# A change to a kernel

A Trainium2 kernel in Tile. Each change is traced through the code before it is run; then its result is given, and at the end why.

## The inputs

From the reference program:

~~~python
kernel_name = 'mk_adj_resnorm_d2_adj_256_4a4ca0'
~~~

The reference program's inputs, by name, type and shape:

~~~text
x: float32 [64, 256, 256]
adj: float32 [64, 256, 256]
L0_gnn_W: float32 [256, 256]
L0_gnn_b: float32 [256]
L0_gnn_alpha: float32 [1]
L1_gnn_w_se: float32 [3, 256]
L1_gnn_b_se: float32 [3]
L1_gnn_conv1_w: float32 [256, 256, 1]
L1_gnn_bn1_g: float32 [256]
L1_gnn_bn1_b: float32 [256]
L1_gnn_bn1_m: float32 [256]
L1_gnn_bn1_v: float32 [256]
L1_gnn_conv2_w: float32 [256, 256, 17]
L1_gnn_bn2_g: float32 [256]
L1_gnn_bn2_b: float32 [256]
L1_gnn_bn2_m: float32 [256]
L1_gnn_bn2_v: float32 [256]
L1_gnn_w_msg: float32 [256, 256]
L1_gnn_b_msg: float32 [256]
L1_gnn_w_ih: float32 [768, 512]
L1_gnn_b_ih: float32 [768]
L1_gnn_w_hh: float32 [768, 256]
L1_gnn_b_hh: float32 [768]
~~~

## The kernel

This version passes the check below.

~~~python
import math
from contextlib import ExitStack
import concourse.bass as bass
import concourse.tile as tile
from concourse import mybir
from concourse.masks import make_identity
from concourse._compat import with_exitstack
F32 = mybir.dt.float32
AF = mybir.ActivationFunctionType
ALU = mybir.AluOpType
AX = mybir.AxisListType
P = 128
LN_EPS = 1e-5
BN_EPS = 1e-5
MIN_ALPHA = 1e-10
def bcast_rows(v, n, rows=P):
    return bass.AP(tensor=v.tensor, offset=v.offset, ap=[[0, rows], [1, n]])
@with_exitstack
def kernel_body(
    ctx: ExitStack,
    tc: tile.TileContext,
    x: bass.AP,
    adj: bass.AP,
    w0T: bass.AP,
    b0: bass.AP,
    alpha: bass.AP,
    w_seT: bass.AP,
    b_se: bass.AP,
    conv1T: bass.AP,
    bn1_g: bass.AP,
    bn1_b: bass.AP,
    bn1_m: bass.AP,
    bn1_v: bass.AP,
    conv2T: bass.AP,
    bn2_g: bass.AP,
    bn2_b: bass.AP,
    bn2_m: bass.AP,
    bn2_v: bass.AP,
    w_msgT: bass.AP,
    b_msg: bass.AP,
    w_ihT: bass.AP,
    b_ih: bass.AP,
    w_hhT: bass.AP,
    b_hh: bass.AP,
    out: bass.AP,
):
    nc = tc.nc
    B, N, D = x.shape
    TAPS = conv2T.shape[1]
    PAD = TAPS // 2
    NSE = w_seT.shape[1]
    NCH = N // P
    DCH = D // P
    FL, NT = 48, 32
    GT = N // NT
    Q = P // GT
    NQ = B // Q
    assert N == 256 and D == 256 and B % Q == 0 and TAPS == FL - NT + 1 and FL == 3 * NT // 2
    const = ctx.enter_context(tc.tile_pool(name="const", bufs=1))
    dram = ctx.enter_context(tc.tile_pool(name="dram", bufs=1, space=bass.MemoryType.DRAM))
    ps = ctx.enter_context(tc.tile_pool(name="ps", bufs=4, space=bass.MemoryType.PSUM))
    psacc = ctx.enter_context(tc.tile_pool(name="psacc", bufs=4, space=bass.MemoryType.PSUM))
    loads = ctx.enter_context(tc.tile_pool(name="loads", bufs=2))
    work = ctx.enter_context(tc.tile_pool(name="work", bufs=2))
    freq = ctx.enter_context(tc.tile_pool(name="freq", bufs=1))
    small = ctx.enter_context(tc.tile_pool(name="small", bufs=4))
    def bank(name):
        return ps.tile([P, 512], F32, tag="bank", name=name)
    def accbank(name):
        return psacc.tile([P, 512], F32, tag="acc", name=name)
    marks = []
    def mark(op):
        marks.append(op.ins)
    xin, ain = {}, {}
    def load(g):
        if g >= B:
            return
        ain[g] = loads.tile([P, NCH, N], F32, name="adj_t")
        nc.sync.dma_start(ain[g], adj[g].rearrange("(c p) m -> p c m", p=P))
        xin[g] = loads.tile([P, NCH, D], F32, name="x_t")
        nc.sync.dma_start(xin[g], x[g].rearrange("(c p) f -> p c f", p=P))
    w0 = const.tile([P, DCH, D], F32)
    b0_t = const.tile([P, D], F32)
    wc1 = const.tile([P, DCH, D + NSE], F32)
    bc1 = const.tile([P, D + NSE], F32)
    wmsg = const.tile([P, DCH, D], F32)
    bmsg_t = const.tile([P, D], F32)
    alpha_t = const.tile([P, 1], F32)
    vectors = const.tile([16, P], F32, name="bn_in")
    neg_half = const.tile([P, 4], F32)
    nc.vector.memset(neg_half, -0.5)
    load(0)
    nc.scalar.dma_start(alpha_t, bcast_rows(alpha, 1))
    nc.scalar.copy(bc1[:, :4], neg_half)
    for i, a in enumerate((bn1_g, bn2_g, bn1_b, bn2_b, bn1_m, bn2_m, bn1_v, bn2_v)):
        (nc.sync if i % 2 else nc.scalar).dma_start(vectors[2 * i : 2 * i + 2], a.rearrange("(c p) -> c p", p=P))
    nc.scalar.dma_start(w0, w0T.rearrange("(k p) o -> p k o", p=P))
    load(1)
    nc.sync.dma_start(b0_t, bcast_rows(b0, D))
    nc.sync.dma_start(wc1[:, :, :D], conv1T.rearrange("(k p) o -> p k o", p=P))
    nc.sync.dma_start(wc1[:, :, D:], w_seT.rearrange("(k p) o -> p k o", p=P))
    nc.sync.dma_start(bc1[:, D:], bcast_rows(b_se, NSE))
    ident = const.tile([P, P], F32)
    make_identity(nc, ident)
    nc.vector.tensor_scalar(alpha_t, alpha_t, MIN_ALPHA, None, op0=ALU.max)
    scols = const.tile([P, NCH, P], F32, name="scols")
    nc.gpsimd.memset(scols, 0.0)
    for c in (NSE, 32 + NSE):
        nc.gpsimd.memset(scols[:, :, c : c + 1], 1.0)
    HALF = 3 * DCH // 2
    wrz = const.tile([P, 7, HALF, D], F32)
    B11, B21, B22, T1, T2, T3, T4 = range(7)
    wn = const.tile([P, 3 * DCH, D], F32)
    brz_t = const.tile([P, 2, D], F32)
    bn_t = const.tile([P, 2, D], F32)
    bn2_bias = const.tile([P, DCH], F32)
    def batch_norms(pool):
        scale = pool.tile([P, D], F32, name="scale")
        p = bank("p_bn")
        nc.tensor.transpose(p[:, :16], vectors, ident[:16, :16])
        cols = pool.tile([P, 4, 4], F32, name="bn")
        nc.vector.tensor_copy(cols.rearrange("p i n -> p (i n)"), p[:, :16])
        g, b, m, v = (cols[:, i, :] for i in range(4))
        nc.vector.tensor_scalar(v, v, BN_EPS, None, op0=ALU.add)
        nc.gpsimd.tensor_tensor(v, v, neg_half, op=ALU.pow)
        nc.vector.tensor_mul(g, g, v)
        nc.vector.tensor_mul(m, m, g)
        nc.vector.tensor_sub(b, b, m)
        nc.vector.tensor_copy(bn2_bias, b[:, 2:4])
        ones = pool.tile([P, P], F32, name="ones")
        nc.vector.memset(ones, 1.0)
        rows = [bank("p_norm") for _ in range(2)]
        for i, col in enumerate((g[:, 0:1], g[:, 1:2], b[:, 0:1], b[:, 1:2], g[:, 2:3], g[:, 3:4])):
            diagonal = pool.tile([P, P], F32, name="diagonal", bufs=2)
            nc.vector.tensor_scalar(diagonal, ident, col, None, op0=ALU.mult)
            nc.tensor.matmul(rows[i // 4][:, i % 4 * P : (i % 4 + 1) * P], ones, diagonal, start=True, stop=True)
        nc.scalar.activation(scale, rows[1][:, :D], AF.Copy, scale=2.0 / FL)
        nc.vector.tensor_mul(
            wc1[:, :, :D], wc1[:, :, :D], rows[0][:, :D].unsqueeze(1).to_broadcast([P, DCH, D])
        )
        nc.vector.tensor_copy(bc1[:, :D], rows[0][:, D:])
        yield scale
    FREQ = tuple(3 * k for k in (-4, 2, -6, 1, 5, -7, -3)) + tuple(3 * k + 1 for k in (*range(8), *range(-8, 0)))
    NF = len(FREQ)
    RE = (1, 4, 6, 8, 9, 10, 11) + tuple(range(16, 32))
    IM = (3, 5, 7, 12, 13, 14, 15) + tuple(range(32, 48))
    NU = NF + 1
    GC = 5
    GW = 52
    NPARTS = 13
    KT = GC * TAPS
    TR = 16
    ud = [dram.tile([NU * GC, GW, D], F32, name=f"ud{i}") for i in range(3)]
    fwd = const.tile([P, GT // 2 + 2, FL], F32)
    DFT_W = {}
    def tables(pool):
        period = pool.tile([1, 25 * FL], F32, name="period")
        for k in range(FL):
            nc.vector.memset(period[:, k::FL], math.cos(2 * math.pi * k / FL))
        def wave(f, sine, n):
            first = 0 if not sine else (3 * FL // 4 if f > 0 else FL // 4)
            return period[:, first : first + abs(f) * (n - 1) + 1 : abs(f)]
        fwd_row = pool.tile([1, FL, FL], F32, name="fwd_row")
        w_row = pool.tile([1, TAPS, 2, NU], F32, name="w_row")
        nc.gpsimd.memset(fwd, 0.0)
        for r in range(2):
            nc.vector.memset(fwd_row[:, :, 2 * r], 1.0)
        nc.vector.memset(fwd_row[:, 1::2, 2], -1.0)
        for n, f in enumerate(FREQ):
            if f < 0 or f % 3 == 0:
                nc.vector.tensor_copy(fwd_row[:, :, RE[n]], wave(f, False, FL))
                nc.vector.tensor_copy(fwd_row[:, :, IM[n]], wave(-f, True, FL))
        parts = fwd_row[:, :, 16:].rearrange("p t (h n) -> p t h n", h=2)
        nc.vector.tensor_copy(parts[:, 0::2, :, :8], parts[:, 0::2, :, 8:])
        nc.vector.tensor_scalar(parts[:, 1::2, :, :8], parts[:, 1::2, :, 8:], -1.0, None, op0=ALU.mult)
        with tc.issue_after(DIAGONAL[0]):
            for r in range(2):
                nc.vector.memset(w_row[:, :, r, NF], (0.5, 1.0)[r])
            nc.vector.memset(w_row[:, 1::2, 1, NF], 0.0)
            for n0, n1 in ((0, 1), (1, 2), (2, 3), (3, 7), (7, NF)):
                nc.vector.tensor_copy(w_row[:, :, 0, n0:n1], fwd_row[:, :TAPS, RE[n0] : RE[n0] + n1 - n0])
            for n0, n1 in ((0, 1), (1, 2), (2, 3), (3, 7), (7, NF)):
                nc.vector.tensor_scalar(
                    w_row[:, :, 1, n0:n1], fwd_row[:, :TAPS, IM[n0] : IM[n0] + n1 - n0], -1.0, None, op0=ALU.mult
                )
        for j in range(GT // 2 + 2):
            first = NT * (j - 1) - PAD
            lo, hi = max(first, 0), min(first + FL, P)
            nc.sync.dma_start(fwd[lo:hi, j, :], fwd_row[:, lo - first : hi - first])
        wt = pool.tile([KT, 2 * NU], F32, name="wt")
        row = w_row.rearrange("p t h n -> p t (h n)")
        for c in range(GC):
            nc.sync.dma_start(wt[c * TR : (c + 1) * TR], row[:, :TR])
            nc.sync.dma_start(wt[GC * TR + c : GC * TR + c + 1], row[:, TR])
        mask = pool.tile([KT, GC], F32, name="mask")
        dft_w = DFT_W[0] = pool.tile([KT, 2, NU, GC], F32, name="dft_w")
        nc.vector.tensor_reduce(
            mask, ident[:KT, : GC * TR].rearrange("p (c t) -> p c t", c=GC), AX.X, ALU.add
        )
        nc.vector.tensor_add(mask, mask, ident[:KT, GC * TR : KT])
        nc.vector.tensor_mul(
            dft_w.rearrange("p h n c -> p (h n) c"), wt.unsqueeze(2).to_broadcast([KT, 2 * NU, GC]),
            mask.unsqueeze(1).to_broadcast([KT, 2 * NU, GC]),
        )
    TAPS_OF = {}
    def load_taps(pool, n):
        if n == NPARTS:
            return
        ng = GW // NPARTS
        tp = TAPS_OF[n] = pool.tile([KT, ng, D], F32, name="taps", bufs=2)
        def taps(c, t, count, step):
            channel = min(c * GW + n * ng, D - ng)
            return bass.AP(
                tensor=conv2T.tensor, offset=conv2T.offset + (channel * TAPS + t) * D,
                ap=[[step * D, count], [TAPS * D, ng], [1, D]],
            )
        for c in range(GC):
            nc.sync.dma_start(tp[c * TR : (c + 1) * TR], taps(c, 0, TR, 1))
        nc.sync.dma_start(tp[GC * TR : KT - 1], taps(0, TR, GC - 1, GW * TAPS))
        nc.sync.dma_start(tp[KT - 1 :], taps(GC - 1, TR, 1, 1))
    def weights(pool, n, scale):
        ng = GW // NPARTS
        load_taps(pool, n + 1)
        tp = TAPS_OF.pop(n)
        nc.vector.tensor_mul(tp, tp, scale[:KT].unsqueeze(1).to_broadcast([KT, ng, D]))
        m = NU * GC
        us = [pool.tile([m, ng, D], F32, name=f"u_set{i}", bufs=2) for i in range(4)]
        for i in range(2):
            for j in range(0, ng, 2):
                p = accbank("p_u").rearrange("p (g o) -> p g o", g=2)
                for h in range(2):
                    nc.tensor.matmul(
                        p[:m, h], DFT_W[0][:, i].rearrange("p n c -> p (n c)"), tp[:, j + h], start=True, stop=True
                    )
                nc.scalar.copy(us[i][:, j : j + 2], p[:m])
            if i == 1:
                nc.vector.tensor_sub(us[3], us[1], us[0])
                nc.gpsimd.tensor_tensor(us[2], us[0], us[1], op=ALU.add)
                for d, u in zip(ud, (us[0], us[3], us[2])):
                    nc.gpsimd.dma_start(d[:, n * ng : (n + 1) * ng], u)
            yield
    def layernorm(y, engine, eps=LN_EPS):
        chunks = range(y.shape[1])
        st = small.tile([P, NCH, nc.vector.BN_STATS_DIM], F32, name="ln_st")
        mv = small.tile([P, NCH, nc.vector.BN_AGGR_DIM], F32, name="ln_mv")
        rs = small.tile([P, NCH], F32, name="ln_rs")
        for c in chunks:
            nc.vector.bn_stats(st[:, c, :], y[:, c, :])
            nc.vector.bn_aggr(mv[:, c, :], st[:, c, :])
        nc.vector.tensor_scalar(rs[:, : len(chunks)], mv[:, : len(chunks), 1], eps, None, op0=ALU.add)
        nc.gpsimd.tensor_tensor(rs[:, : len(chunks)], rs[:, : len(chunks)], neg_half[:, : len(chunks)], op=ALU.pow)
        if engine is nc.vector:
            for c in chunks:
                nc.vector.tensor_scalar(
                    y[:, c, :], y[:, c, :], mv[:, c, 0:1], rs[:, c : c + 1], op0=ALU.subtract, op1=ALU.mult
                )
        else:
            mr = small.tile([P, NCH], F32, name="ln_mr")
            nc.vector.scalar_tensor_tensor(mr[:, : len(chunks)], mv[:, : len(chunks), 0], -1.0, rs[:, : len(chunks)], op0=ALU.mult, op1=ALU.mult)
            for c in chunks:
                nc.scalar.activation(
                    y[:, c, :], y[:, c, :], AF.Identity, bias=mr[:, c : c + 1], scale=rs[:, c : c + 1]
                )
    xc_d = [dram.tile([Q, N, D], F32, name=f"xc_d{q}") for q in range(NQ)]
    x1_d = [dram.tile([Q, N, D], F32, name=f"x1_d{q}") for q in range(NQ)]
    xn_d = [dram.tile([P, 2 * DCH, N], F32, name=f"xn_d{g}") for g in range(B)]
    ADJT, X1, X_SCALED, DIAGONAL = {}, {}, {}, {}
    def layer0(g):
        a_t, x_t = ain.pop(g), xin.pop(g)
        adjT = work.tile([P, NCH, 3, P], F32, name="adjT", bufs=3)
        ADJT[g] = adjT
        deg = small.tile([P, NCH], F32, name="deg")
        def degrees():
            for c in range(NCH):
                nc.scalar.activation(
                    adjT[:, c, 0:2, :].rearrange("p n q -> p (n q)"), a_t[:, c, :], AF.Copy,
                    accum_out=deg[:, c : c + 1],
                )
        if g == 1:
            with tc.issue_after(X_SCALED[0]):
                degrees()
        else:
            degrees()
        nc.vector.scalar_tensor_tensor(deg, deg, 0.0, deg, op0=ALU.is_equal, op1=ALU.add)
        dis = small.tile([P, NCH], F32, name="dis")
        nc.gpsimd.tensor_tensor(dis, deg, neg_half[:, :NCH], op=ALU.pow)
        adeg = small.tile([P, NCH], F32, name="adeg")
        nc.vector.tensor_scalar(adeg, deg, alpha_t, None, op0=ALU.mult)
        p = bank("p_adjT").rearrange("p (c n) -> p c n", c=NCH)
        for mc in range(NCH):
            for c in range(NCH):
                nc.tensor.transpose(p[:, mc, c * P : (c + 1) * P], a_t[:, c, mc * P : (mc + 1) * P], ident)
        copied = nc.scalar.copy(adjT[:, :, 0:3:2, :], p.rearrange("p c (n q) -> p c n q", q=P))
        for mc in range(NCH):
            DIAGONAL[g] = nc.vector.scalar_tensor_tensor(
                adjT[:, mc, 1, :], ident, adeg[:, mc : mc + 1], adjT[:, mc, 2 * mc, :],
                op0=ALU.mult, op1=ALU.add,
            ).ins
        x1 = work.tile([P, NCH, D], F32, name="x1")
        X1[g] = x1
        with tc.issue_after(copied.ins) if g < 2 else ExitStack():
            for c in range(NCH):
                X_SCALED[g] = nc.scalar.activation(x1[:, c, :], x_t[:, c, :], AF.Copy, scale=dis[:, c : c + 1]).ins
        nc.gpsimd.tensor_tensor(x_t, x_t, b0_t.unsqueeze(1).to_broadcast([P, NCH, D]), op=ALU.add)
        yield
        hT = work.tile([P, DCH, N], F32, name="hT", bufs=1)
        p = bank("p_hT").rearrange("p (k n) -> p k n", k=DCH)
        for k in range(DCH):
            for mc in range(NCH):
                nc.tensor.matmul(
                    p[:, k, :], x1[:, mc, k * P : (k + 1) * P],
                    adjT[:, mc, 1 - mc : 3 - mc, :].rearrange("p n q -> p (n q)"),
                    start=mc == 0, stop=mc == NCH - 1,
                )
        nc.scalar.copy(hT, p)
        yield
        p = bank("p_out0").rearrange("p (c o) -> p c o", c=NCH)
        for c in range(NCH):
            for k in range(DCH):
                nc.tensor.matmul(
                    p[:, c, :], hT[:, k, c * P : (c + 1) * P], w0[:, k, :], start=k == 0, stop=k == DCH - 1
                )
        for c in range(NCH):
            mark(
                nc.vector.scalar_tensor_tensor(
                    x1[:, c, :], p[:, c, :], dis[:, c : c + 1], x_t[:, c, :], op0=ALU.mult, op1=ALU.add
                )
            )
        layernorm(x1, nc.scalar)
        nc.scalar.dma_start(x1_d[g // Q][g % Q].rearrange("(c p) d -> p c d", p=P), x1)
        yield
    def layer1(g, V, place):
        x1, adjT = X1.pop(g), ADJT.pop(g)
        xn = work.tile([P, 2 * DCH, N], F32, name="xn")
        x1T = xn[:, :DCH]
        p = bank("p_x1T").rearrange("p (k n) -> p k n", k=DCH)
        for k in range(DCH):
            for c in range(NCH):
                nc.tensor.transpose(p[:, k, c * P : (c + 1) * P], x1[:, c, k * P : (k + 1) * P], ident)
        nc.scalar.copy(x1T, p)
        yield
        h = work.tile([P, NCH, D + NSE], F32, name="h", bufs=1)
        for c in range(NCH):
            p = bank("p_conv1")[:, : D + NSE]
            for k in range(DCH):
                nc.tensor.matmul(
                    p, x1T[:, k, c * P : (c + 1) * P], wc1[:, k, :], start=k == 0, stop=k == DCH - 1
                )
            mark(nc.vector.tensor_tensor(h[:, c, :], p, bc1, op=ALU.add))
        nc.scalar.activation(h[:, :, :D], h[:, :, :D], AF.Relu)
        s3 = h[:, :, D:]
        cols = scols.rearrange("p c (q r) -> p c q r", r=32)
        nc.vector.tensor_copy(cols[:, :, :, :NSE], s3.unsqueeze(2).to_broadcast([P, NCH, 4, NSE]))
        sq3 = small.tile([P, NCH, NSE], F32, name="sq3")
        nc.vector.scalar_tensor_tensor(sq3, s3, -1.0, s3, op0=ALU.mult, op1=ALU.mult)
        nsq = small.tile([P, NCH], F32, name="nsq")
        nc.vector.tensor_reduce(nsq, sq3, AX.X, ALU.add)
        nc.vector.tensor_scalar(
            cols[:, :, 2:4, NSE], nsq.unsqueeze(2).to_broadcast([P, NCH, 2]), 0.5, None, op0=ALU.mult
        )
        yield
        msg = work.tile([P, NCH, D], F32, name="msg", bufs=1)
        p = bank("p_msg").rearrange("p (c d) -> p c d", c=NCH)
        for c in range(NCH):
            for k in range(DCH):
                nc.tensor.matmul(
                    p[:, c, :], x1T[:, k, c * P : (c + 1) * P], wmsg[:, k, :], start=k == 0, stop=k == DCH - 1
                )
        mark(nc.vector.tensor_tensor(msg, p, bmsg_t.unsqueeze(1).to_broadcast([P, NCH, D]), op=ALU.add))
        nc.scalar.activation(msg, msg, AF.Relu)
        yield
        mid = GT // 2
        for k in range(DCH):
            p = bank("p_dft")
            for c, t0, t1 in ((0, 0, mid + 1), (1, mid - 1, GT)):
                first = t0 + 1 - c * mid
                nc.tensor.matmul(
                    p[:, t0 * FL : t1 * FL], h[:, c, k * P : (k + 1) * P],
                    fwd[:, first : first + t1 - t0, :].rearrange("p t f -> p (t f)"),
                    start=c == 0, stop=True, skip_group_check=c == 1,
                )
            nc.scalar.copy(
                V[:, :, k, place * GT : (place + 1) * GT],
                p[:, : GT * FL].rearrange("p (t f) -> p f t", f=FL),
            )
        yield
        p = bank("p_rows")
        for c in range(NCH):
            nc.tensor.transpose(p[:, c * P : (c + 1) * P], scols[:, c, :], ident)
        dl = work.tile([64, N], F32, name="dist_l", bufs=1)
        nc.scalar.copy(dl, p[0:64, :N])
        dr = work.tile([64, N], F32, name="dist_r", bufs=1)
        nc.vector.tensor_copy(dr, p[64:P, :N])
        yield
        aT = work.tile([P, NCH, 2, P], F32, name="aT", bufs=1)
        for c in range(NCH):
            rows = slice(32 * c, 32 * c + 32)
            p = bank("p_dist")[:, :N]
            nc.tensor.matmul(p, dl[rows, c * P : (c + 1) * P], dr[rows, :], start=True, stop=True)
            nc.scalar.activation(aT[:, c].rearrange("p n q -> p (n q)"), p, AF.Exp, bias=nsq[:, c : c + 1], scale=2.0)
        mark(nc.vector.tensor_mul(aT, aT, adjT[:, :, 0:3:2, :]))
        yield
        p = bank("p_nmp").rearrange("p (k n) -> p k n", k=DCH)
        for k in range(DCH):
            for mc in range(NCH):
                nc.tensor.matmul(
                    p[:, k, :], msg[:, mc, k * P : (k + 1) * P], aT[:, mc].rearrange("p n q -> p (n q)"),
                    start=mc == 0, stop=mc == NCH - 1,
                )
        nc.scalar.copy(xn[:, DCH:], p)
        nc.scalar.dma_start(xn_d[g], xn)
        yield
    VM = freq.tile([P, FL, D], F32, name="VM")
    V, M = VM.rearrange("p f (k q) -> p f k q", k=DCH), VM
    def load_u(n, i):
        u = ustream.tile([P, DCH, D], F32, name="u")
        nc.sync.dma_start(
            u, ud[i][n * GC : (n + 1) * GC].rearrange("c g o -> (c g) o")[:D].rearrange("(k p) o -> p k o", p=P)
        )
        return u
    def product(p, j, v, u):
        for k in range(DCH):
            nc.tensor.matmul(p[:, j * D : (j + 1) * D], v[:, k, :], u[:, k, :], start=k == 0, stop=k == DCH - 1)
    def half(p):
        return p.rearrange("p (j o) -> p j o", j=2)
    PAIRS = [(0,), (1, 2), (3, 4), (5, 6)] + [(7 + i, 15 + i) for i in (0, 4, 1, 5, 2, 6, 3, 7)]
    STEPS = len(PAIRS)
    AB = {}
    def of_pair(T, at, step):
        first, last = at[PAIRS[step][0]], at[PAIRS[step][-1]]
        return T[:, first : last + 1 : max(last - first, 1)]
    def sums(step):
        AB[step] = freq.tile([P, 2, DCH, P], F32, name="ab", bufs=2)
        nc.vector.tensor_add(AB[step][:, : len(PAIRS[step])], of_pair(V, RE, step), of_pair(V, IM, step))
    def products(step):
        ab = AB.pop(step)
        if step + 1 < STEPS:
            sums(step + 1)
        if step == 0:
            p = accbank("p_real")
            for r in range(2):
                product(p, r, V[:, 2 * r], load_u(NF, r))
            nc.scalar.copy(M[:, 0:3:2, :], half(p))
            sub2(M[:, 0, :], M[:, 2, :])
            yield
        count = len(PAIRS[step])
        re, im = of_pair(M, RE, step), of_pair(M, IM, step)
        p = {}
        for t, v in ((1, of_pair(V, RE, step)), (0, ab), (2, of_pair(V, IM, step))):
            q = accbank(f"p_k{t}")
            for j, n in enumerate(PAIRS[step]):
                product(q, j, v[:, j], load_u(n, t))
            p[t] = half(q)[:, :count]
            if t == 0:
                nc.scalar.copy(re, p[0])
            elif t == 2:
                nc.vector.tensor_add(im, re, p[1])
                nc.vector.tensor_sub(re, re, p[2])
            yield
    def sub2(lo, hi):
        nc.vector.tensor_sub(hi, lo, hi)
        nc.vector.scalar_tensor_tensor(lo, lo, 2.0, hi, op0=ALU.mult, op1=ALU.subtract)
    def add2(lo, hi):
        nc.vector.tensor_add(hi, lo, hi)
        nc.vector.scalar_tensor_tensor(lo, lo, 2.0, hi, op0=ALU.mult, op1=ALU.subtract)
    def blocks(first, by, count=1):
        return bass.AP(
            tensor=M.tensor, offset=M.offset + first * D, ap=[list(M.ap[0]), [by * D, 2], [1, count * D]]
        )
    def four(re, im):
        by = im - re
        sub2(blocks(re, by, 2), blocks(re + 2, by, 2))
        yield
        sub2(blocks(re, by), blocks(re + 1, by))
        yield
        add2(M[:, re + 2, :], M[:, im + 3, :])
        yield
        sub2(M[:, im + 2, :], M[:, re + 3, :])
    stt = nc.vector.scalar_tensor_tensor
    def real_part(t, x, y, angle):
        c, s = math.cos(angle), math.sin(angle)
        if abs(c) >= abs(s):
            stt(t, y, -s / c, x, op0=ALU.mult, op1=ALU.add)
            return c
        stt(t, x, c / s, y, op0=ALU.mult, op1=ALU.subtract)
        return s
    def imaginary_part(t, x, y, angle):
        c, s = math.cos(angle), math.sin(angle)
        if abs(c) >= abs(s):
            stt(t, x, s / c, y, op0=ALU.mult, op1=ALU.add)
            return c
        stt(t, y, c / s, x, op0=ALU.mult, op1=ALU.add)
        return s
    def turned(re, im, angle):
        t = freq.tile([P, 2, D], F32, name="turn", bufs=3)
        x, y = M[:, re, :], M[:, im, :]
        real_part(t[:, int(re > im), :], x, y, angle)
        return imaginary_part(t[:, int(re < im), :], x, y, angle), t
    ORDER = (0, 2, 1, 3, 4, 6, 5, 7)
    def real_transform():
        sub2(M[:, 0:3:2, :], M[:, 1:4:2, :])
        yield
        sub2(M[:, 4:6, :].rearrange("p a o -> p (a o)"), M[:, 6:8, :].rearrange("p a o -> p (a o)"))
        add2(M[:, 6, :], M[:, 7, :])
        r = math.sqrt(0.5)
        for i, by in enumerate((-1.0, 1.0, -r, r)):
            stt(M[:, 4 + i, :], M[:, 4 + i, :], by, M[:, i, :], op0=ALU.mult, op1=ALU.add)
        stt(M[:, 0:4, :], M[:, 0:4, :], 2.0, M[:, 4:8, :], op0=ALU.mult, op1=ALU.subtract)
        yield
        run(four(8, 12))
        yield
        nc.vector.tensor_sub(M[:, 8, :], M[:, 0, :], M[:, 8, :])
        nc.vector.tensor_add(M[:, 12, :], M[:, 4, :], M[:, 12, :])
        for i, x, y in ((1, 9, 13), (2, 10, 14), (3, 15, 11)):
            angle = math.pi * ORDER[i] / 8
            t = freq.tile([P, 2, D], F32, name="turn", bufs=3)
            by = real_part(t[:, 0, :], M[:, x, :], M[:, y, :], angle)
            imaginary_part(t[:, 1, :], M[:, x, :], M[:, y, :], angle)
            stt(M[:, 8 + i, :], t[:, 0, :], -by, M[:, i, :], op0=ALU.mult, op1=ALU.add)
            stt(M[:, 12 + i, :], t[:, 1, :], by, M[:, 4 + i, :], op0=ALU.mult, op1=ALU.add)
            yield
        stt(M[:, 0:8, :], M[:, 0:8, :], 2.0, M[:, 8:16, :], op0=ALU.mult, op1=ALU.subtract)
        yield
    CR, CI = 16, 32
    def complex_begin(step):
        i = PAIRS[step][0] - 7
        sub2(blocks(CR + i, 16), blocks(CR + i + 8, 16))
        yield
        if i >= 4:
            i -= 4
            sub2(blocks(CR + i, 16), blocks(CR + i + 4, 16))
            yield
            add2(M[:, CR + 8 + i, :], M[:, CI + 12 + i, :])
            sub2(M[:, CI + 8 + i, :], M[:, CR + 12 + i, :])
            yield
    def four_turned(re, im, angle):
        by, low = abs(re - im), min(re, im)
        z = [blocks(low + i, by) for i in range(4)]
        c2, t2 = turned(re + 2, im + 2, 2 * angle)
        yield
        stt(z[2], t2, -c2, z[0], op0=ALU.mult, op1=ALU.add)
        stt(z[0], t2, c2, z[0], op0=ALU.mult, op1=ALU.add)
        yield
        c1, t1 = turned(re + 1, im + 1, angle)
        yield
        c3, t3 = turned(re + 3, im + 3, 3 * angle)
        yield
        stt(z[3], t3, -c3 / c1, t1, op0=ALU.mult, op1=ALU.add)
        stt(t1, t3, c3 / c1, t1, op0=ALU.mult, op1=ALU.add)
        yield
        stt(z[1], t1, -c1, z[0], op0=ALU.mult, op1=ALU.add)
        stt(z[0], t1, c1, z[0], op0=ALU.mult, op1=ALU.add)
        yield
        for lo, hi, by in ((re + 2, im + 3, c1), (im + 2, re + 3, -c1)):
            stt(M[:, hi, :], M[:, hi, :], by, M[:, lo, :], op0=ALU.mult, op1=ALU.add)
            stt(M[:, lo, :], M[:, lo, :], 2.0, M[:, hi, :], op0=ALU.mult, op1=ALU.subtract)
            yield
    def output(q, n, re, im):
        plain = M[:, n // 8 * 8 + ORDER.index(n % 8), :]
        x, y = M[:, re, :], M[:, im, :]
        t = freq.tile([P, 2, D], F32, name="turn", bufs=3)
        by = [real_part(t[:, j, :], x, y, 2 * math.pi * (n + 16 * j) / FL) for j in range(2)]
        yield
        low = min(re, im)
        for j in range(2):
            stt(M[:, low + 16 * j, :], t[:, j, :], by[j], plain, op0=ALU.mult, op1=ALU.add)
        nc.sync.dma_start(
            xc_d[q].rearrange("g (t a b) d -> (g t) a b d", a=2, b=16)[:, :, n, :], M[:, low : low + 17 : 16, :]
        )
        yield
    def complex_end(q):
        yield from four(CR, CI)
        yield
        for n, i, exchanged in ((0, 0, 0), (8, 1, 0), (4, 2, 0), (12, 3, 1)):
            yield from output(q, n, (CR, CI)[exchanged] + i, (CI, CR)[exchanged] + i)
        add2(M[:, CR + 4 : CR + 6, :], M[:, CI + 6 : CI + 8, :])
        yield
        sub2(M[:, CI + 4 : CI + 6, :], M[:, CR + 6 : CR + 8, :])
        yield
        for n, re, im, angle in ((2, CR + 4, CI + 4, math.pi / 4), (6, CI + 6, CR + 6, 3 * math.pi / 4)):
            low = min(re, im)
            c, t = turned(re + 1, im + 1, angle)
            yield
            stt(blocks(low + 1, 16), t, -c, blocks(low, 16), op0=ALU.mult, op1=ALU.add)
            stt(blocks(low, 16), t, c, blocks(low, 16), op0=ALU.mult, op1=ALU.add)
            yield
            yield from output(q, n, re, im)
            yield from output(q, n + 8, re + 1, im + 1)
        for n, re, im, angle in ((1, CR + 8, CI + 8, math.pi / 8), (3, CI + 12, CR + 12, 3 * math.pi / 8)):
            yield from four_turned(re, im, angle)
            yield from output(q, n, re, im)
            yield from output(q, n + 8, re + 1, im + 1)
            yield from output(q, n + 4, re + 2, im + 2)
            yield from output(q, n + 12, im + 3, re + 3)
    GATE, CONV, SUMS = {}, {}, {}
    def load_conv(g):
        CONV[g] = gate.tile([P, NCH, D], F32, name="xc_g")
        nc.sync.dma_start(CONV[g], xc_d[g // Q][g % Q].rearrange("(c p) d -> p c d", p=P))
    def load_gate(g):
        x1 = gate.tile([P, NCH, D], F32, name="x1_g")
        nc.sync.dma_start(x1, x1_d[g // Q][g % Q].rearrange("(c p) d -> p c d", p=P))
        inputs = gate.tile([P, 3 * DCH, N], F32, name="inputs")
        nc.sync.dma_start(inputs[:, : 2 * DCH], xn_d[g])
        GATE[g] = x1, inputs
    def residual(g):
        nc.gpsimd.dma_start(
            CONV[g], x1_d[g // Q][g % Q].rearrange("(c p) d -> p c d", p=P), accum_op=ALU.add
        )
    def transposed(g):
        xc = CONV.pop(g)
        xcT = GATE[g][1][:, 2 * DCH :]
        p = bank("p_xcT").rearrange("p (k n) -> p k n", k=DCH)
        for k in range(DCH):
            for c in range(NCH):
                nc.tensor.transpose(p[:, k, c * P : (c + 1) * P], xc[:, c, k * P : (k + 1) * P], ident)
        for k in range(DCH):
            nc.scalar.activation(xcT[:, k], p[:, k], AF.Relu, bias=bn2_bias[:, k : k + 1])
    def halves(inputs):
        return [inputs[:, i * HALF : (i + 1) * HALF, c * P : (c + 1) * P] for c in range(2) for i in range(2)]
    def input_sums(g):
        A11, A12, A21, A22 = halves(GATE[g][1])
        S = SUMS[g] = gate.tile([P, 4, HALF, P], F32, name="sums", bufs=1)
        nc.gpsimd.tensor_tensor(S[:, 0], A21, A22, op=ALU.add)
        second = nc.gpsimd.tensor_tensor(S[:, 1], S[:, 0], A11, op=ALU.subtract)
        with tc.issue_after(second.ins):
            nc.gpsimd.tensor_tensor(S[:, 2], A11, A21, op=ALU.subtract)
            nc.gpsimd.tensor_tensor(S[:, 3], A12, S[:, 1], op=ALU.subtract)
    def gru(g):
        following = g % Q + 1 < Q
        (x1, inputs), S = GATE.pop(g), SUMS.pop(g)
        trz = gate.tile([P, 4, D], F32, name="trz", bufs=1)
        nn = gate.tile([P, NCH, D], F32, name="nn", bufs=1)
        if following:
            load_gate(g + 1)
        A11, A12, A21, A22 = halves(inputs)
        def block(p, j, a, b):
            for k in range(HALF):
                nc.tensor.matmul(
                    p[:, j * D : (j + 1) * D], a[:, k], wrz[:, b, k], start=k == 0, stop=k == HALF - 1
                )
        p15, p26 = accbank("p_rz"), accbank("p_rz")
        block(p15, 0, A11, B11)
        block(p26, 0, A12, B21)
        block(p15, 1, S[:, 0], T1)
        block(p26, 1, S[:, 1], T2)
        yield
        if following:
            residual(g + 1)
        first = gate.tile([P, 2, D], F32, name="first", tag="gn")
        mark(nc.vector.tensor_add(first, half(p15), brz_t))
        nc.vector.tensor_add(trz[:, 0:2], first[:, 0:1].to_broadcast([P, 2, D]), half(p26))
        p7, p34 = accbank("p_rz"), accbank("p_rz")
        block(p7, 0, S[:, 2], T3)
        block(p34, 0, S[:, 3], B22)
        block(p34, 1, A22, T4)
        nc.vector.tensor_add(trz[:, 3], trz[:, 1], p7[:, :D])
        mark(nc.vector.tensor_add(trz[:, 1:3], trz[:, 1:4:2], half(p34)))
        nc.scalar.activation(trz[:, 0:4:2], trz[:, 0:4:2], AF.Tanh, scale=0.5)
        nc.vector.tensor_add(trz[:, 1:4:2], trz[:, 1:4:2], first[:, 1:2].to_broadcast([P, 2, D]))
        nc.scalar.activation(trz[:, 1:4:2], trz[:, 1:4:2], AF.Tanh, scale=0.5)
        if following:
            transposed(g + 1)
        yield
        for c in range(NCH):
            terms = [(inputs[:, k, c * P : (c + 1) * P], wn[:, k]) for k in range(3 * DCH)]
            if c == 0 and following:
                input_sums(g + 1)
            if c == 1 and g % Q + 2 < Q:
                load_conv(g + 2)
            p = accbank("p_n")
            for o, part in ((1, terms[:DCH]), (0, terms[DCH:])):
                for j, (lhsT, w) in enumerate(part):
                    nc.tensor.matmul(
                        p[:, o * D : (o + 1) * D], lhsT, w, start=j == 0, stop=j == len(part) - 1
                    )
            gn = gate.tile([P, 2, D], F32, name="gn")
            mark(nc.vector.tensor_add(gn, p.rearrange("p (i d) -> p i d", i=2), bn_t))
            nc.vector.scalar_tensor_tensor(
                gn[:, 1, :], trz[:, 2 * c], 1.0, gn[:, 1, :], op0=ALU.add, op1=ALU.mult
            )
            nc.vector.scalar_tensor_tensor(
                gn[:, 0, :], gn[:, 1, :], 0.5, gn[:, 0, :], op0=ALU.mult, op1=ALU.add
            )
            nc.scalar.activation(nn[:, c, :], gn[:, 0, :], AF.Tanh)
            if g == B - 1:
                part = slice(c, c + 1)
            elif c == NCH - 1:
                part = slice(0, NCH)
            else:
                yield
                continue
            y, t, n = x1[:, part], trz[:, 1:4:2][:, part], nn[:, part]
            mark(nc.vector.scalar_tensor_tensor(y, t, 3.0, y, op0=ALU.add, op1=ALU.mult))
            nc.vector.scalar_tensor_tensor(n, t, 1.0, n, op0=ALU.subtract, op1=ALU.mult)
            nc.vector.tensor_sub(y, y, n)
            layernorm(y, nc.scalar, 4 * LN_EPS)
            nc.scalar.dma_start(out[g].rearrange("(c p) d -> p c d", p=P)[:, part], y)
            yield
    def merge(main, other, every=1):
        for i, _ in enumerate(main):
            yield
            if i % every == every - 1 and next(other, "end") != "end":
                yield
        yield from other
    def chain(*stages):
        for stage in stages:
            yield from stage
    def take(stage, n):
        for _ in range(n):
            if next(stage, "end") == "end":
                return
            yield
    def both(a, b):
        while [s for s in (a, b) if next(s, "end") != "end"]:
            yield
    def run(stage):
        for _ in stage:
            pass
    def paced(main, other, rate):
        marks.clear()
        due = 0
        for _ in main:
            for i in marks:
                due += rate
                while due >= 1:
                    due -= 1
                    with tc.issue_after(i):
                        next(other, "end")
            marks.clear()
            yield
    PLACES = (("other",), ("layer0",), (), (), ("layer0",), ("other", "layer0"), ())
    def graphs(first, part, V, others):
        for i in part:
            load(first + i + 3)
            given = {"layer0": layer0(first + i + 2) if first + i + 2 < B else iter(()), "other": others[i]}
            for piece, _ in enumerate(layer1(first + i, V, i)):
                yield
                for name in PLACES[piece]:
                    if next(given[name], "end") != "end":
                        yield
            yield from given["other"]
    with tc.tile_pool(name="setup", bufs=1) as setup:
        load_taps(setup, 0)
        nc.sync.dma_start(wmsg, w_msgT.rearrange("(k p) o -> p k o", p=P))
        nc.sync.dma_start(bmsg_t, bcast_rows(b_msg, D))
        firsts = merge(layer0(0), layer0(1))
        run(take(firsts, 2))
        tables(setup)
        run(take(firsts, 2))
        scale2 = next(batch_norms(setup))
        run(firsts)
        load(2)
        def gate_weights():
            for b, half_inputs, cols in ((B11, 0, 0), (T1, 0, 1), (B21, 1, 0), (B22, 1, 1)):
                at = slice(cols * D, (cols + 1) * D)
                if half_inputs == 0:
                    parts = ((slice(0, DCH), w_hhT), (slice(DCH, HALF), w_ihT[D : D + P]))
                else:
                    parts = ((slice(0, 1), w_ihT[D + P :]), (slice(1, HALF), w_ihT[:D]))
                for k, w in parts:
                    nc.sync.dma_start(wrz[:, b, k], w[:, at].rearrange("(k p) o -> p k o", p=P))
            for k, w in ((0, w_hhT), (DCH, w_ihT[D:]), (2 * DCH, w_ihT[:D])):
                nc.sync.dma_start(wn[:, k : k + DCH], w[:, 2 * D :].rearrange("(k p) o -> p k o", p=P))
            yield
            yield
            for to, a, b in ((T3, B22, T1), (T1, T1, B11), (T2, B22, T1), (T4, B21, T2)):
                nc.vector.tensor_sub(wrz[:, to], wrz[:, a], wrz[:, b])
            yield
        more_weights = gate_weights()
        others = [weights(setup, i, scale2) for i in range(NPARTS)]
        others += [take(more_weights, 1) for i in range(NPARTS, Q)]
        run(graphs(0, range(Q), V, others))
        bih_t = setup.tile([P, 3 * D], F32, name="bih", tag="taps", bufs=2)
        nc.sync.dma_start(bih_t, bcast_rows(b_ih, 3 * D))
        bhh_t = setup.tile([P, 3 * D], F32, name="bhh", tag="taps", bufs=2)
        nc.sync.dma_start(bhh_t, bcast_rows(b_hh, 3 * D))
        brz = brz_t.rearrange("p i d -> p (i d)")
        nc.vector.tensor_add(brz, bih_t[:, : 2 * D], bhh_t[:, : 2 * D])
        nc.vector.tensor_sub(brz_t[:, 1], brz_t[:, 1], brz_t[:, 0])
        nc.vector.tensor_copy(bn_t[:, 0, :], bih_t[:, 2 * D :])
        nc.vector.tensor_copy(bn_t[:, 1, :], bhh_t[:, 2 * D :])
    ustream = ctx.enter_context(tc.tile_pool(name="ustream", bufs=6))
    EARLY = 4
    def open_ahead(graphs):
        scope = ExitStack()
        pool = scope.enter_context(tc.tile_pool(name="ahead", bufs=1))
        return scope, graphs, pool.tile([P, FL, DCH, graphs * GT], F32, name="V2")
    def gates(q, part):
        for i in part:
            if i == 0:
                load_conv(q * Q)
                load_gate(q * Q)
                yield
                load_conv(q * Q + 1)
                residual(q * Q)
                yield
                transposed(q * Q)
                yield
                input_sums(q * Q)
                yield
            yield from gru(q * Q + i)
    def nothing():
        return iter(())
    RATES = (1.2, 0.85, 0.85, 1.35)
    scope, AHEAD, V2 = open_ahead(12)
    late = nothing()
    for q in range(NQ):
        first = (q + 1) * Q
        more = q + 1 < NQ
        end = complex_end(q)
        if more:
            if q:
                others = [take(late, 3 if i % 3 == 0 else 2) for i in range(AHEAD)]
            else:
                others = [nothing() for _ in range(AHEAD)]
            begin = graphs(first, range(AHEAD), V2, others)
        sums(0)
        real = real_transform()
        for step in range(STEPS):
            if step < 4:
                run(products(step))
            else:
                run(merge(products(step), take(real, 1)))
                run(complex_begin(step))
            if q:
                run(take(late, (0, 1, 1, 1, 1, 1, 2, 1, 2, 1, 2, 1)[step] if more else step % 2))
            else:
                run(take(begin, 3))
        run(real)
        if not q:
            run(paced(begin, end, RATES[q]))
        elif more:
            run(paced(chain(merge(take(late, 20), take(begin, 6), 3), begin), end, RATES[q]))
        else:
            run(paced(late, end, RATES[q]))
            run(end)
        if more:
            run(late)
            run(end)
            for f in range(0, FL, 12):
                nc.scalar.copy(V[:, f : f + 12, :, : AHEAD * GT], V2[:, f : f + 12])
            if q == 0:
                scope.close()
                gate = ctx.enter_context(tc.tile_pool(name="gate", bufs=2))
            early = gates(q, range(EARLY))
            others = [take(early, 5 if q == 0 else 2) for _ in range(Q)]
            run(graphs(first, range(AHEAD, Q), V, others))
            run(early)
            if q == 0:
                scope, AHEAD, V2 = open_ahead(6)
                ctx.enter_context(scope)
            late = gates(q, range(EARLY, Q))
        else:
            run(gates(q, range(Q)))
_OUT = ((64, 256, 256), "float32")
def kernel(**inputs):
    import numpy as _np
    import concourse.bacc as _bacc
    import concourse.tile as _tile
    from concourse import mybir as _mybir
    from concourse.bass_utils import run_bass_kernel_spmd as _run
    i = {k: _np.asarray(v) for k, v in inputs.items()}
    given = {
        "x": i["x"],
        "adj": i["adj"],
        "w0T": i["L0_gnn_W"].T,
        "b0": i["L0_gnn_b"],
        "alpha": i["L0_gnn_alpha"],
        "w_seT": i["L1_gnn_w_se"].T,
        "b_se": i["L1_gnn_b_se"],
        "conv1T": i["L1_gnn_conv1_w"][:, :, 0].T,
        "bn1_g": i["L1_gnn_bn1_g"],
        "bn1_b": i["L1_gnn_bn1_b"],
        "bn1_m": i["L1_gnn_bn1_m"],
        "bn1_v": i["L1_gnn_bn1_v"],
        "conv2T": i["L1_gnn_conv2_w"].transpose(1, 2, 0),
        "bn2_g": i["L1_gnn_bn2_g"],
        "bn2_b": i["L1_gnn_bn2_b"],
        "bn2_m": i["L1_gnn_bn2_m"],
        "bn2_v": i["L1_gnn_bn2_v"],
        "w_msgT": i["L1_gnn_w_msg"].T,
        "b_msg": i["L1_gnn_b_msg"],
        "w_ihT": i["L1_gnn_w_ih"].T,
        "b_ih": i["L1_gnn_b_ih"],
        "w_hhT": i["L1_gnn_w_hh"].T,
        "b_hh": i["L1_gnn_b_hh"],
    }
    nc = _bacc.Bacc("TRN2", target_bir_lowering=False, num_devices=1)
    arrays, args = {}, []
    for name, a in given.items():
        a = _np.ascontiguousarray(a)
        arrays[f"in_{name}_dram"] = a
        args.append(nc.dram_tensor(f"in_{name}_dram", a.shape, _mybir.dt.from_np(a.dtype), kind="ExternalInput").ap())
    shape, dtype = _OUT
    args.append(nc.dram_tensor("out_dram", shape, _mybir.dt.from_np(_np.dtype(dtype)), kind="ExternalOutput").ap())
    with _tile.TileContext(nc) as tc:
        kernel_body(tc, *args)
    r = _run(nc, [arrays], core_ids=[0])
    return r.results[0]["out_dram"]
~~~

## The check

Each version is built for the chip and then run in the instruction-level simulator with its race detector on. The run must end, and the outputs must be finite and agree with the reference within bounds. A version can fail by a data race, a semaphore race, a deadlock, NaN or inf, wrong values, a read of memory that it has not written, or a refusal by the build. The simulator fills memory that was never written with NaN and refuses most reads of bytes that still belong to an earlier tile. Tile gives a tile its slot at its first write; tiles of one tag take their slots in the order in which the code first writes them, while other ready work may be reordered; a deadlock over slots is found when the kernel is built. The race detector takes semaphore waits and drains, with what follows from them, as order. Queue order serves between TensorE's matmuls and transposes, except in the row-tile case below; on another engine it does not order a compute instruction's write after an earlier compute instruction's read, whatever the distance. It also counts as data races, when nothing orders them, two engines on one PSUM bank and 32-partition quadrant, reads included; two matmuls from different row tiles of one tiling mode into one bank and quadrant; and two Pool instructions in which different Q7 cores both read or both write the same 16 partitions, the cores being counted from each operand's start partition. A wait on an engine's compute instruction covers its earlier compute instructions. Most reads of SBUF or PSUM bytes last written under another tensor's name are refused, padding included.

## Change 1, to the kernel above

~~~diff
--- before.py
+++ after.py
@@ -390,7 +390,7 @@
         dl = work.tile([64, N], F32, name="dist_l", bufs=1)
         nc.scalar.copy(dl, p[0:64, :N])
         dr = work.tile([64, N], F32, name="dist_r", bufs=1)
-        nc.vector.tensor_copy(dr, p[64:P, :N])
+        nc.scalar.copy(dr, p[64:P, :N])
         yield
         aT = work.tile([P, NCH, 2, P], F32, name="aT", bufs=1)
         for c in range(NCH):
@@ -728,16 +728,23 @@
                         next(other, "end")
             marks.clear()
             yield
-    PLACES = (("other",), ("layer0",), (), (), ("layer0",), ("other", "layer0"), ())
+    PLACES = (("other",), ("layer0",), (), (), ("layer0",), ("other", "layer0", "next"), ())
     def graphs(first, part, V, others):
+        stages = {i: layer1(first + i, V, i) for i in part}
         for i in part:
             load(first + i + 3)
-            given = {"layer0": layer0(first + i + 2) if first + i + 2 < B else iter(()), "other": others[i]}
-            for piece, _ in enumerate(layer1(first + i, V, i)):
-                yield
+            given = {
+                "layer0": layer0(first + i + 2) if first + i + 2 < B else iter(()), "other": others[i],
+                "next": stages.get(i + 1, iter(())),
+            }
+            for piece in range(len(PLACES)):
+                if piece or i == part[0]:
+                    next(stages[i], "end")
+                    yield
                 for name in PLACES[piece]:
                     if next(given[name], "end") != "end":
                         yield
+            run(stages[i])
             yield from given["other"]
     with tc.tile_pool(name="setup", bufs=1) as setup:
         load_taps(setup, 0)
@@ -780,7 +787,7 @@
         nc.vector.tensor_copy(bn_t[:, 0, :], bih_t[:, 2 * D :])
         nc.vector.tensor_copy(bn_t[:, 1, :], bhh_t[:, 2 * D :])
     ustream = ctx.enter_context(tc.tile_pool(name="ustream", bufs=6))
-    EARLY = 4
+    EARLY = (4, 4, 2)
     def open_ahead(graphs):
         scope = ExitStack()
         pool = scope.enter_context(tc.tile_pool(name="ahead", bufs=1))
@@ -801,13 +808,17 @@
             yield from gru(q * Q + i)
     def nothing():
         return iter(())
-    RATES = (1.2, 0.85, 0.85, 1.35)
+    RATES = (1.35, 0.9, 0.9, 1.15)
     scope, AHEAD, V2 = open_ahead(12)
+    def copies(V2, graphs):
+        for f in range(0, FL, 4):
+            nc.scalar.copy(V[:, f : f + 4, :, : graphs * GT], V2[:, f : f + 4])
+            yield
     late = nothing()
     for q in range(NQ):
         first = (q + 1) * Q
         more = q + 1 < NQ
-        end = complex_end(q)
+        end = chain(complex_end(q), copies(V2, AHEAD) if more else iter(()))
         if more:
             if q:
                 others = [take(late, 3 if i % 3 == 0 else 2) for i in range(AHEAD)]
@@ -825,7 +836,7 @@
             if q:
                 run(take(late, (0, 1, 1, 1, 1, 1, 2, 1, 2, 1, 2, 1)[step] if more else step % 2))
             else:
-                run(take(begin, 3))
+                run(take(begin, 3 if step < 6 else 2))
         run(real)
         if not q:
             run(paced(begin, end, RATES[q]))
@@ -837,19 +848,17 @@
         if more:
             run(late)
             run(end)
-            for f in range(0, FL, 12):
-                nc.scalar.copy(V[:, f : f + 12, :, : AHEAD * GT], V2[:, f : f + 12])
             if q == 0:
                 scope.close()
                 gate = ctx.enter_context(tc.tile_pool(name="gate", bufs=2))
-            early = gates(q, range(EARLY))
+            early = gates(q, range(EARLY[q]))
             others = [take(early, 5 if q == 0 else 2) for _ in range(Q)]
             run(graphs(first, range(AHEAD, Q), V, others))
             run(early)
             if q == 0:
                 scope, AHEAD, V2 = open_ahead(6)
                 ctx.enter_context(scope)
-            late = gates(q, range(EARLY, Q))
+            late = gates(q, range(EARLY[q], Q))
         else:
             run(gates(q, range(Q)))
 _OUT = ((64, 256, 256), "float32")
~~~

### Trace

1. The hunks, in order.
- `dr` copy: VectorE becomes ScalarE, PSUM `p[64:P, :N]` to SBUF `dist_r`.
- `PLACES`/`graphs`: the `layer1` generators of a part are made up front, and piece 0 of graph i+1 (tag `xn`, bank `p_x1T`) runs after piece 5 of graph i.
- `EARLY` becomes the tuple (4, 4, 2), indexed by q.
- `RATES` becomes (1.35, 0.9, 0.9, 1.15).
- New `copies` generator: 12 ScalarE copies `V2[:, f : f + 4]` to `V`, chained behind `complex_end(q)` in `end`.
- `take(begin, 3 if step < 6 else 2)`: fewer pieces of `begin` run before the pacing.
- The old copy loop, which stood after `run(late)` and `run(end)`, is removed.

2. `dr` copy. ScalarE may read PSUM and write SBUF; both copies of that bank are now on one engine, so no two engines read the bank at once there. The output is [64, 256] from a 64-partition input, with the same shapes as before. Legal.

3. Is piece 0 of graph i+1 too early for its inputs? `layer1` begins with `X1.pop(g), ADJT.pop(g)`. `layer0(first + i + 2)` is called at pieces 1, 4 and 5 of graph i, so `layer0` of graph i+1 finished during graph i-1. For graphs 0 and 1 `run(firsts)` finished it in setup. The entries exist.

4. Slots for the moved piece. `xn` has 2 buffers in `work`: xn(i+1) is first written at piece 5 of graph i, while xn(i) still waits for `scalar.copy(xn[:, DCH:], p)` at piece 6. It takes the slot of xn(i-1), whose last read, `dma_start(xn_d[g], xn)`, was emitted at piece 6 of graph i-1. No cycle. `x1` has 2 buffers: x1(g+2) at piece 1 needs x1(g), last read by its transposes at piece 0 and by its store. `adjT` has 3 buffers, and adjT(g+2) needs adjT(g-1), last read at piece 5 of g-1. These resolve.

5. Part ends. For i = 11 of `range(12)`, `stages.get(12, iter(()))` is empty, and the next part runs piece 0 through `i == part[0]`. `layer1` has 7 yields, and `run(stages[i])` only ends it. `V` is per part and `place` per graph. Every piece runs once.

6. `EARLY[q]` is used only under `more`, so q = 0, 1, 2, which fits three entries. `range(EARLY[q])` and `range(EARLY[q], Q)` cover 0..15 together.

7. `copies` binds the current `V2` and `AHEAD` when `end` is created: 12 graphs at q = 0, 6 later. `run(end)` precedes `scope.close()`, so the pool is open for every copy. Writing `V`, the same bytes as `M`, after the last `output` is tracked by Tile from program order.

8. Question: can a copy be emitted before all of `V2` has been written? Formerly the loop stood after `run(paced(begin, end, ...))`, hence after all of `begin`. Now `paced` calls `next(other, "end")` according to marks, and nothing in `copies` checks that `begin` is exhausted. The counts decide it.

9. Yields of `complex_end`. `four` gives 3 and one more yield follows: 4. Four `output` calls at 2 each bring it to 12. The `add2` and `sub2` yields bring it to 14. The n = 2, 6 loop gives 1 + 1 + 2 + 2 = 6 each: 26. The n = 1, 3 loop gives 8 from `four_turned` plus 8 from four outputs, 16 each: 58. Calls 1..58 belong to `complex_end`; call 59 emits the first copy and call 70 the twelfth.

10. Yields of `begin` at q = 0. `others` are `nothing()`. A middle graph gives conv, layer0 a, msg, dft, rows, layer0 b, aT, layer0 c, next, nmp = 10; graph 0 gives 11 and graph 11 gives 9. Before the pacing, `take` consumes 6·3 + 6·2 = 30: all 11 of graph 0, 10 of graph 1, and 9 of graph 2, up to its "next". Only nmp of graph 2 is left there, and it has no mark.

11. Marks per graph: conv1 has 2 (one per c), msg 1, aT 1, and `layer0`'s out0 2, so 6. At q = 0, g + 2 is at most 29 < 64, so `layer0` is always present. Graphs 3..11 remain: 54 marks. `paced` clears earlier marks at its start.

12. First trip: mark 1 makes due 1.35 and one call. Middle: mark 43 gives 58.05, so 58 calls, the end of `complex_end`'s yields. Mark 44 gives 59.4, so call 59: the first copy. Seven graphs (3..9) hold 42 marks, so mark 44 is the second conv mark of graph 10. The twelfth copy, call 70, falls at mark 52 (70.2), the aT mark of graph 11.

13. At mark 44 graph 10 has run only its conv piece. Its DFT piece, `nc.scalar.copy(V[:, :, k, place * GT : (place + 1) * GT], ...)` with V being `V2`, comes two pieces of `layer1` later, and graph 11's comes a graph later. The first copy reads `V2[:, 0:4]` over all 12 * 8 = 96 columns, so columns 80..95 are unwritten at that point in program order.

14. Does dependency tracking close this? Tile orders a read after writes traced before it; the DFT writes are traced afterwards, so they are made to wait for the copy (a WAR edge), never the reverse. `issue_after(i)` only adds edges to an earlier instruction, and only from instructions on that instruction's engine; the marks are on VectorE, the copies on ScalarE. `V2` is a new tile of pool "ahead", opened after `setup` closed, and holds 48·2·96·4 = 36,864 bytes per partition. Its columns 80..95 hold either never-written bytes or bytes of earlier setup tiles.

15. Later rounds. At q = 1 `late` adds gate marks to begin's 36, roughly 78 at 0.9, about 70 calls, so copies may also precede the last graphs there, reading stale `V2` of the same tile. Round 0 comes first regardless.

16. Forecast: slots, generator order and the `dr` move hold up. The certain fault is in round 0: the paced copies start in graph 10 and read the `V2` columns of graphs 10 and 11 before their DFT pieces write them. The simulator should refuse that read before any NaN or wrong value could be judged.

Verdict before the run: it reads memory that it has not written, or goes out of bounds (chance of passing: 4 in 100).

### Result

The version read memory that it had not written, or went out of bounds.

~~~text
RuntimeError: Attempt to read data for sbuf tensor V2_2764 (id: 452) accessed memory that's potentially conflicting with
  - period_258 (line 157, id: 39)
  - fwd_row_307 (line 163, id: 40)
~~~

## Trying a fix

Steps 13 and 14 found this fault: the refused read is the paced copy of `V2`, whose unwritten columns still hold setup's `period` and `fwd_row`. A repair must hold every copy until the last ahead graph's DFT is traced, in step 15's rounds too; a guard in `copies` keeps the pacing.

~~~diff
--- before.py
+++ after.py
@@ -266,4 +266,5 @@
     xn_d = [dram.tile([P, 2 * DCH, N], F32, name=f"xn_d{g}") for g in range(B)]
     ADJT, X1, X_SCALED, DIAGONAL = {}, {}, {}, {}
+    DFT_DONE = set()
     def layer0(g):
         a_t, x_t = ain.pop(g), xin.pop(g)
@@ -385,4 +386,5 @@
             )
         yield
+        DFT_DONE.add(g)
         p = bank("p_rows")
         for c in range(NCH):
@@ -811,5 +813,7 @@
     RATES = (1.35, 0.9, 0.9, 1.15)
     scope, AHEAD, V2 = open_ahead(12)
-    def copies(V2, graphs):
+    def copies(V2, graphs, last):
+        while last not in DFT_DONE:
+            yield
         for f in range(0, FL, 4):
             nc.scalar.copy(V[:, f : f + 4, :, : graphs * GT], V2[:, f : f + 4])
@@ -819,5 +823,5 @@
         first = (q + 1) * Q
         more = q + 1 < NQ
-        end = chain(complex_end(q), copies(V2, AHEAD) if more else iter(()))
+        end = chain(complex_end(q), copies(V2, AHEAD, first + AHEAD - 1) if more else iter(()))
         if more:
             if q:
~~~

Each copy now follows, in program order, all DFT writes of its round's ahead graphs, so Tile makes it wait for them. In round 0 the guard opens before mark 52 and calls 69 to 72 emit four copies; `run(end)` emits the other eight. The wait loop cannot hang, since `begin` is exhausted before `run(end)`. No tile grows. The remaining risk is a fault in the later rounds, which the refused read kept from running. Chance of passing: 88 in 100.

The patched version passed the check.

The patch cures the fault: by the guard, each round's copies are traced behind its ahead graphs' DFT writes, and the pass shows the later rounds clean too (not run on a chip). "must hold every copy" is too strong: copying only the columns of finished graphs would do too, in `copies`. Given up is part of the pacing: by count, eight of round 0's twelve copies wait for `run(end)`.

## Why change 1 failed

By the language's dependency tracking, a read waits only for writes already traced; later writes wait for the read. The removed loop was safe because it stood after `paced` had exhausted `begin`.

A chip would meet the fault too: by the code's order, two of twelve copies precede graph 10's DFT and ten precede graph 11's, and nothing copies those columns again, so `V` keeps stale values (not run).

The trace in hindsight. The forecast of the trace was right, and steps 8 to 14 decided it; the recounts hold. Step 13's "has run only its conv piece" overlooks graph 10's piece 0, which the change runs after piece 5 of graph 9; the DFT piece is still two pieces away, so the conclusion stands.

Step 15 is false in "reading stale `V2` of the same tile" for q = 1: `open_ahead(6)` makes a new `V2` at the end of round 0, and q = 1 is its first use. Its "roughly 78" marks and "about 70 calls" hold as estimates; the exact counts are 79 and 71. The early copy there is real: call 59 falls at mark 66, while the last ahead graph's DFT follows mark 74. In the patched version the guard holds that call.

To carry over. When a bulk copy moves from after a producing generator into one paced by another's marks, count at which mark each of its pieces is emitted and check that every column which that piece reads has been written by then in program order.
